# A change to a kernel

A Trainium2 kernel in raw Bass. Each change is traced through the code before it is run; then its result is given, and at the end why.

## The inputs

From the reference program:

~~~python
kernel_name = 'mk_seq_preln_d1_jaxref_r8_1f655e'
_drawn_inputs = setup_inputs
def setup_inputs(seed: int=0):
    np.random.seed(seed)
    _w = jnp.asarray
    def _L0_attn_setup():
        import jax, jax.numpy as jnp
        import numpy as np
        B, T, D, H = (4, 256, 128, 16)
        HD = D // H
        EPS = 1e-05
        NEG = 10000000000.0
        key = jax.random.key(seed)
        k1, k2, k3 = jax.random.split(key, 3)
        return {'target': jax.random.normal(k1, (B, T, D), dtype=jnp.float32), 'w_qkv': jax.random.normal(k2, (D, 3 * D), dtype=jnp.float32) * 0.02, 'w_proj': jax.random.normal(k3, (D, D), dtype=jnp.float32) * (0.02 / np.sqrt(24.0)), 'b_proj': jnp.zeros((D,), dtype=jnp.float32), 'ln_gamma': jnp.ones((D,), dtype=jnp.float32), 'ln_beta': jnp.zeros((D,), dtype=jnp.float32)}
    _L0_attn_in = _L0_attn_setup()
    def _L0_ffn_setup():
        import jax, jax.numpy as jnp
        import numpy as np
        D_MODEL = 128
        D_HIDDEN = 512
        NUM_BANKS = 16
        NUM_SELECTED = 2
        key = jax.random.key(seed)
        ks = jax.random.split(key, 7)
        s = 0.02
        return {'tensor': jax.random.normal(ks[0], (4, 128, D_MODEL), dtype=jnp.float32), 'Wr': jax.random.normal(ks[1], (D_MODEL, NUM_BANKS), dtype=jnp.float32) * s, 'br': jnp.zeros((NUM_BANKS,), dtype=jnp.float32), 'W1': jax.random.normal(ks[2], (NUM_BANKS, D_MODEL, D_HIDDEN), dtype=jnp.float32) * s, 'b1': jnp.zeros((NUM_BANKS, D_HIDDEN), dtype=jnp.float32), 'W2': jax.random.normal(ks[3], (NUM_BANKS, D_HIDDEN, D_MODEL), dtype=jnp.float32) * s, 'b2': jnp.zeros((NUM_BANKS, D_MODEL), dtype=jnp.float32)}
    _L0_ffn_in = _L0_ffn_setup()
    _d = {'L0_attn_target': _L0_attn_in['target'], 'L0_attn_w_qkv': _L0_attn_in['w_qkv'], 'L0_attn_w_proj': _L0_attn_in['w_proj'], 'L0_attn_b_proj': _L0_attn_in['b_proj'], 'L0_attn_ln_gamma': _L0_attn_in['ln_gamma'], 'L0_attn_ln_beta': _L0_attn_in['ln_beta'], 'L0_ffn_Wr': _L0_ffn_in['Wr'], 'L0_ffn_br': _L0_ffn_in['br'], 'L0_ffn_W1': _L0_ffn_in['W1'], 'L0_ffn_b1': _L0_ffn_in['b1'], 'L0_ffn_W2': _L0_ffn_in['W2'], 'L0_ffn_b2': _L0_ffn_in['b2']}
    _x0 = _d['L0_attn_target']
    _d['L0_attn_target'] = jax.random.normal(jax.random.fold_in(jax.random.key(seed), 1), (8, 512, 128), dtype=_x0.dtype)
    del _x0
    return _d
def setup_inputs(seed=0):
    import zlib
    import numpy as np
    out = dict(_drawn_inputs(seed))
    spreads = {'L0_attn_b_proj': (0.0, 0.1),
     'L0_attn_ln_gamma': (1.0, 0.2),
     'L0_attn_ln_beta': (0.0, 0.1),
     'L0_ffn_br': (0.0, 0.8),
     'L0_ffn_b1': (0.0, 0.8),
     'L0_ffn_b2': (0.0, 0.8)}
    factors = {'L0_attn_w_qkv': 8.0,
     'L0_attn_w_proj': 8.0,
     'L0_ffn_Wr': 7.653,
     'L0_ffn_W1': 8.0,
     'L0_ffn_W2': 8.0}
    for name, (base, spread) in spreads.items():
        noise = np.random.default_rng([zlib.crc32(name.encode()), seed]).standard_normal(out[name].shape)
        drawn = base * np.exp(spread * noise) if base else spread * noise
        out[name] = jnp.asarray(drawn.astype(out[name].dtype))
    for name, factor in factors.items():
        out[name] = (out[name] * factor).astype(out[name].dtype)
    return out
~~~

## The kernel

This version passes the check below. Parts that the changes do not touch are left out, as marked.

~~~python
from contextlib import ExitStack
import concourse.bass as bass
from concourse import mybir
F32 = mybir.dt.float32
BF16 = mybir.dt.bfloat16
I32 = mybir.dt.int32
U32 = mybir.dt.uint32
ALU = mybir.AluOpType
ACT = mybir.ActivationFunctionType
AX = mybir.AxisListType
P = 128
EPS = 1e-5
MASKED = -1e30
SKIP = 1 << 20
# ... lines 15 to 20 left out
EXTRA = {
# ... lines 22 to 33 left out
    (2, 3): [("SCATTER0", -2)],
    (2, 4): [("LN2N", -1), ("KOUT", 2), ("SCATTER1", -2)],
    (2, 5): [("X1", -1), ("STA", 2)],
    (2, 6): [("SCATTER2", -2)],
    (3, 0): [("LN3S", -1), ("SCATTER3", -2)],
    (3, 1): [("STORE1", -1), ("SCATTER4", -2)],
    (3, 2): [("LN3C", -1)],
    (3, 3): [("SCATTER5", -2)],
    (3, 4): [("LN3N", -1), ("SCATTER6", -2)],
    (3, 5): [("V", 1)],
    (3, 6): [("SCATTER7", -2)],
}
def moe_block(nc, x_in, w_qkv, w_proj, b_proj, gamma, beta, w_r, b_r, w1, b1, w2, b2, out):
    B, T, D = x_in.shape
    E, _, HID = w1.shape
    H, HD, G = 16, D // 16, 4
    HH = H // 2
    NT = T // P
    NS = H // G
    ROWS = T * B + P
    TILES = (2 * B * T + E * (P - 1)) // P
    TILES += TILES % 2
    HC = HID // P
    RW = D + 2
    KQ = 9 * HD
    MROW = 96
    SCALE = float(HD) ** -0.5
    assert D == P and NT == 4 and NS == 4 and B % 2 == 0
    routed = nc.dram_tensor("routed_rows", [E * ROWS + P, RW], F32).ap()
# ... lines 63 to 67 left out
    with ctx:
        def sb(name, shape, dt=F32):
            return ctx.enter_context(nc.sbuf_tensor(name, shape, dt))
        def sem(name):
            return ctx.enter_context(nc.semaphore(name))
# ... lines 73 to 75 left out
        before = sb("before", [P, P], BF16)
# ... lines 77 to 84 left out
        w_raw = sb("w_raw", [P, 3 * D])
        wq_p = sb("wq_p", [P, D])
        wk_p = sb("wk_p", [P, D])
        wp = sb("wp", [P, D])
        wr = sb("wr", [P, E])
        brb = sb("brb", [P, E])
# ... lines 91 to 99 stand in the diff
        parts = [sb(f"parts{i}", [P, 3, T], BF16) for i in range(2)]
        resid = sb("resid", [P, T])
        qs = sb("qs", [P, 2, H, T], BF16)
        ks = sb("ks", [P, 2, H, T], BF16)
# ... lines 104 to 111 left out
        on = [sb(f"on{i}", [P, NT, D]) for i in range(2)]
        aT = sb("aT", [P, T])
        xr = sb("xr", [P, NT, D])
        xnr = sb("xnr", [P, NT, D])
# ... lines 116 to 124 left out
        rows = [[sb(f"rows{i}{c}", [P, NT, RW]) for c in range(2)] for i in range(2)]
# ... lines 126 to 147 left out
        cum3 = sb("cum3", [P, E, E])
        cum = sb("cum", [P, E])
# ... lines 150 to 162 stand in the diff
        ydest = [sb(f"ydest{i}", [P, 1], U32) for i in range(2)]
        w2s = qs[:, :, :, :].rearrange("p a h t -> p (a h t)").bitcast(F32).rearrange("p (e c m) -> p e c m", e=E, c=HC)
        b2b = pr[:, 0:E * D].rearrange("p (e m) -> p e m", e=E)
        fin = ks[:, :, :, :].rearrange("p a h t -> p (a h t)").bitcast(F32).rearrange("p (n i c d) -> p n i c d", n=B, i=NT, c=2)
        OFF = [0, G * 512, G * 896, G * 1152]
        QN = [T - P * k for k in range(NT)]
        prob_of = [pr[:, OFF[k]:OFF[k] + G * QN[k]].rearrange("p (h q) -> p h q", h=G) for k in range(NT)]
        pU = ctx.enter_context(nc.psum_tensor("pU", [P, 2, 2, 512], F32))
        pS = ctx.enter_context(nc.psum_tensor("pS", [P, 2, 512], F32))
        pO = ctx.enter_context(nc.psum_tensor("pO", [P, 512], F32))
        pM = ctx.enter_context(nc.psum_tensor("pM", [P, 512], F32))
# ... lines 174 to 180 stand in the diff
        s_w1 = sem("w1_in")
        s_w2 = sem("w2_in")
        s_wperm = sem("q_k_weights_ordered")
        s_b1 = sem("b1_turned")
        s_x = [sem(f"x_in{i}") for i in range(2)]
        s_stat = [sem(f"ln{k}_stats") for k in range(3)]
        s_mv = [sem(f"ln{k}_mean_var") for k in range(3)]
        s_coef = [sem(f"ln{k}_coef") for k in range(3)]
        s_norm = [sem(f"ln{k}_normed") for k in range(3)]
# ... lines 190 to 199 left out
        s_qout = sem("q_parts_out")
        s_kout = sem("k_parts_out")
# ... lines 202 to 209 left out
        s_mr = [sem(f"maxima_in_stack{i}") for i in range(2)]
        s_s = sem("bank_scores")
# ... lines 212 to 227 left out
        s_r = sem("router_product")
        s_lg = sem("router_steps")
        s_le = sem("router_exp")
        s_cp = sem("prefix_product")
# ... lines 232 to 245 stand in the diff
        s_y = sem("y_product")
        s_yb = sem("y_bias")
# ... lines 248 to 250 left out
        s_fin = [sem(f"results_in{i}") for i in range(B)]
# ... lines 252 to 254 left out
        def due(n):
            return max(n, 0) if isinstance(n, int) else n
        def held(eng, n):
            if isinstance(n, int):
                return due(n)
            n = eng.to_reg(n)
            eng.wait_ge(s_const, 1)
            return n
# ... lines 263 to 288 left out
                    elif has(0):
                        do(name, i, g)
# ... lines 291 to 309 stand in the diff
                                 q_parts[q, i, half][None, :, :].to_broadcast([3, HD, HH * T])).then_inc(s_st[half], 16)
# ... lines 311 to 322 stand in the diff
                        sp.wait_ge(s_norm[0], held(sp, n + 1))
                        sp.dma_start(xn_store[n].rearrange("(i p) d -> p i d", p=P), xn[:, :, :]).then_inc(s_xout, 16)
                    elif name == "RELOAD":
# ... lines 326 to 328 left out
                        sp.dma_start(xr[:, :, :], x_in[n].rearrange("(i p) d -> p i d", p=P)).then_inc(s_re, 16)
                        sp.dma_start(xnr[:, :, :], xn_store[n].rearrange("(i p) d -> p i d", p=P)).then_inc(s_re, 16)
                    elif name == "QOUT":
# ... lines 332 to 334 left out
                        sp.dma_start(q_parts[pb].rearrange("i g d (h t) -> (g d h) i t", t=T), parts[0][:, :, :]).then_inc(s_qout, 16)
                    elif name == "KOUT":
                        n = b + k
                        sp.wait_ge(s_lo, held(sp, 2 * n + 2))
                        for half in range(2):
                            sp.dma_start(k_parts[pb, half].rearrange("j d (h t) -> (d h) j t", t=T),
                                         parts[1][64 * half:64 * half + 64, :, :]).then_inc(s_kout, 16)
# ... lines 342 to 345 left out
                    elif name == "M":
                        n1 = 4 * b + (4 + g - 1)
                        q, gm = (g - 1) % 2, (g - 1) % 4
                        pq = (pb + 1) % 2 if g else pb
                        sp.wait_ge(s_nmT, held(sp, n1 + 1))
                        if not isinstance(b, int) or n1 >= 2:
                            sp.wait_ge(s_mr[q], held(sp, 8 * (n1 - q)))
                        sp.dma_start(qs[MROW:MROW + 3, pq, G * gm:G * gm + G, :], nmT[q][:, :]).then_inc(s_mr[q], 16)
                    elif name == "STORE1":
                        n = b + k
                        sp.wait_ge(s_x1, held(sp, 2 * n + 2))
                        sp.dma_start(x1[:, 4 * n:4 * n + 4, :] if isinstance(n, int) else x1[:, bass.ds(4 * n, 4), :],
# ... lines 358 to 379 stand in the diff
                if not isinstance(t, int) or t >= XG:
                    sp.wait_ge(s_yg, held(sp, t - XG + 1))
                    sp.wait_ge(s_yi, held(sp, t - XG + 1))
                at = sp.value_load(table[0:1, 1, t:t + 1] if isinstance(t, int) else table[0:1, 1, bass.ds(t, 1)],
                                   min_val=0, max_val=E * ROWS)
                sp.dma_start(xg[q][:, :], routed[bass.ds(at, P), :]).then_inc(s_g[q], 16)
            for t in range(XG):
                load_rows(t, t)
            with sp.Fori(XG, TILES, XG) as t:
                for q in range(XG):
                    load_rows(t + q, q)
            for q in range(2):
                sp.wait_ge(s_ys[q], held(sp, 16 * TILES // 2))
# ... lines 393 to 398 left out
            sp.wait_ge(s_out, 16 * B)
        @block.gpsimd
        def _(pool):
            pool.memset(ident[:, :], 0.0).then_inc(s_pc, 1)
            pool.memset(maskneg[:, :, :], 0.0).then_inc(s_pc, 1)
            pool.memset(before[:, :], 1.0).then_inc(s_pc, 1)
            pool.memset(onesb[:, :], 1.0).then_inc(s_pc, 1)
            pool.memset(neg_half[:, :], -0.5).then_inc(s_pc, 1)
            pool.memset(upto[:, :, :], 1.0).then_inc(s_pc, 1)
            pool.iota(iota_i[:, 0:E], pattern=[[1, E]], base=0, channel_multiplier=0).then_inc(s_pc, 1)
            pool.iota(iota_i[:, E:2 * E], pattern=[[ROWS, E]], base=0, channel_multiplier=0).then_inc(s_pc, 1)
# ... lines 410 to 418 stand in the diff
                               pattern=[[0, 2], [-1, P]], channel_multiplier=1).then_inc(s_pc, 1)
            pool.affine_select(out=before[:, :], in_=before[:, :], compare_op=ALU.is_ge, fill=0.0, base=-1,
                               pattern=[[1, P]], channel_multiplier=-1).then_inc(s_pc, 1)
            pool.affine_select(out=upto[:, :, :], in_=upto[:, :, :], compare_op=ALU.is_ge, fill=0.0, base=0,
                               pattern=[[1, E], [-1, E]], channel_multiplier=0).then_inc(s_pc, 1)
            pool.tensor_copy(iota_e[:, :], iota_i[:, 0:E]).then_inc(s_pc, 1)
            pool.tensor_copy(region[:, :], iota_i[:, E:2 * E]).then_inc(s_pc, 1)
# ... lines 426 to 432 stand in the diff
                def do(name, k, g):
                    if name == "SPLIT":
# ... lines 435 to 450 left out
                    elif name in ("Q2", "K2"):
                        n, c = b + k, int(name == "K2")
                        pool.wait_ge(s_mid, held(pool, 2 * n + c + 1))
                        pool.tensor_tensor(parts[c][:, 2, :], resid[:, :], parts[c][:, 1, :], ALU.subtract).then_inc(s_lo, 1)
                    elif name in ("LN1C", "LN2C", "LN3C"):
                        n, j = b + k, int(name[2]) - 1
                        pool.wait_ge(s_mv[j], held(pool, n + 1))
                        pool.wait_ge(s_norm[j], held(pool, n))
                        pool.tensor_scalar(veps[:, j, :], mv[:, j, :, 1], EPS, None, ALU.add).then_inc(s_coef[j], 1)
                        pool.wait_ge(s_coef[j], held(pool, 4 * n + 1))
                        pool.tensor_tensor(rstd[:, j, :], veps[:, j, :], neg_half[:, :], ALU.pow).then_inc(s_coef[j], 1)
                        pool.wait_ge(s_coef[j], held(pool, 4 * n + 2))
# ... lines 463 to 468 stand in the diff
                        pool.tensor_tensor(xnr[:, :, :], xnr[:, :, :], bprojb[:, None, :].to_broadcast([P, NT, D]), ALU.add).then_inc(s_xb, 1)
                        pool.tensor_tensor(xr[:, :, :], xr[:, :, :], betab[:, None, :].to_broadcast([P, NT, D]), ALU.add).then_inc(s_xb, 1)
                    elif name == "X1":
                        n = b + k
                        pool.wait_ge(s_norm[1], held(pool, n + 1))
                        pool.tensor_tensor(z[:, :, :], z[:, :, :], gammab[:, None, :].to_broadcast([P, NT, D]), ALU.mult).then_inc(s_x1, 1)
                        pool.wait_ge(s_x1, held(pool, 2 * n + 1))
                        pool.wait_ge(s_xb, held(pool, 2 * n + 2))
                        pool.wait_ge(s_norm[2], held(pool, n))
                        pool.wait_ge(s_x1d, held(pool, 16 * n))
                        pool.tensor_tensor(x1w[:, :, :], z[:, :, :], xr[:, :, :], ALU.add).then_inc(s_x1, 1)
                    elif name.startswith("SCATTER"):
                        n, q = b + k, pb
                        pool.wait_ge(s_cs, held(pool, CS * n + 6))
                        pool.wait_ge(s_row, held(pool, n + 1))
                        i, c = divmod(int(name[-1]), 2)
                        pool.indirect_dma_start(
                            routed[:, :], bass.IndirectOffsetOnAxis(ap=dest[q][:, c, i:i + 1], axis=0),
                            rows[q][c][:, i, :], None).then_inc(s_sc[q], 16)
                walk(has, do)
            steps(pool, step)
            def store(t, q):
                pool.wait_ge(s_yg, held(pool, t + 1))
                pool.wait_ge(s_yi, held(pool, t + 1))
                pool.indirect_dma_start(results[:, :], bass.IndirectOffsetOnAxis(ap=ydest[q][:, 0:1], axis=0), yg[q][:, :], None,
                                        bounds_check=2 * B * T - 1, oob_is_err=False).then_inc(s_ys[q], 16)
            with pool.Fori(0, TILES, 2) as t:
                store(t, 0)
# ... lines 497 to 510 stand in the diff
                        slot, i = 4 * b + g, k
                        kb, h = ([(0, j) for j in range(4)] + [(1, j) for j in range(4)] + [(2, 0), (2, 2), (3, 0)])[i]
                        nh = [1, 1, 2, 4][kb]
                        if h == 0:
                            act.wait_ge(s_pv, due(4 * slot - 3 + kb))
                        act.wait_ge(s_s, 11 * slot + i + 1)
                        act.activation(prob_of[kb][:, h:h + nh, :],
                                       pS[:, (g + i) % 2, 0:nh * QN[kb]].rearrange("p (h q) -> p h q", h=nh),
                                       ACT.Exp, scale=SCALE).then_inc(s_e, 1)
                    elif name == "OE":
                        slot = 4 * b + (g - 1)
                        act.wait_ge(s_pv, 4 * slot + 4)
                        act.wait_ge(s_nt, due(slot))
                        act.copy(oT[:, :], pO[:, :]).then_inc(s_oT, 1)
                    elif name == "M":
                        n1, q = 4 * b + (4 + g - 1), (g - 1) % 2
                        act.wait_ge(s_mt, n1 + 1)
                        act.wait_ge(s_mr[q], due(8 * (n1 - q)))
                        act.copy(nmT[q][:, :], pMb[0:3 * G, 0:T]).then_inc(s_nmT, 1)
                    elif name == "X":
                        act.wait_ge(s_xt, n + 1)
                        act.wait_ge(s_vmm, due(n - 1))
                        act.copy(xnT[pb][:, :], pM[:, :]).then_inc(s_xnT, 1)
# ... lines 534 to 540 stand in the diff
                        act.wait_ge(s_res, 2 * n + c + 1)
                        act.copy(parts[c][:, 1, :], resid[:, :]).then_inc(s_mid, 1)
                    elif name == "V":
                        q = (pb + 1) % 2
                        act.wait_ge(s_vmm, n + 1)
                        act.wait_ge(s_pv, due(16 * (n - 1)))
                        act.copy(va[q][:, :, :, 0:HD], pM[:, :].rearrange("p (i h d) -> p i h d", i=NT, h=H)).then_inc(s_v, 1)
                    elif name == "LN1N":
                        act.wait_ge(s_xt, due(n))
                        act.wait_ge(s_xout, due(16 * n))
                        norm(0, n, xn, xin[pb])
                    elif name == "LN2N":
# ... lines 553 to 559 stand in the diff
                    elif name == "A":
                        act.wait_ge(s_at, n + 1)
                        act.wait_ge(s_pj, due(n))
# ... lines 563 to 584 stand in the diff
                if not isinstance(t, int) or t >= 2:
                    act.wait_ge(s_ys[q % 2], due(8 * (t - q % 2)))
                act.activation(yg[q % 2][:, :], yb[q % 2][:, :], ACT.Identity, scale=xg[q][:, D + 1:D + 2]).then_inc(s_yg, 1)
            act.wait_ge(s_tb, TB_END)
            tile(0, 0)
            for t in range(1, XG):
                tile(t, t)
                gate(t - 1, t - 1)
            with act.Fori(XG, TILES, XG) as t:
                for q in range(XG):
# ... lines 595 to 598 left out
        def _(pe):
# ... lines 600 to 613 left out
            def step(b, pb, has):
# ... lines 615 to 624 left out
                def do(name, k, g):
# ... lines 626 to 710 left out
                    elif name == "R":
# ... lines 712 to 715 left out
                        last.then_inc(s_r, 1)
                    elif name == "C":
                        pe.wait_ge(s_lg, LG * n + 11)
                        pe.wait_ge(*last_left(s_cs, CS * n + 2))
# ... lines 720 to 723 left out
                        for j in range(NT):
                            last = pe.matmul(pM[:, NT * E:(NT + 1) * E], onesb[:, :], hotb[:, j, :], start=False, stop=(j == NT - 1), skip_group_check=True)
                        last.then_inc(s_cp, 1)
                walk(has, do)
            steps(pe, step)
            pe.wait_ge(s_tb, TB_COLS)
            pe.wait_ge(*last_use[0])
            for j in range(2):
                last = pe.matmul(pM[0:1, j * P:(j + 1) * P], tv[:, 4 + j:5 + j], ident[:, :], start=True, stop=True)
            last.then_inc(s_tm, 1)
# ... lines 734 to 741 stand in the diff
                pe.transpose(pM[:, 0:P], xg[q][:, 0:D], ident[:, :]).then_inc(s_gt, 1)
            def first(t, q):
                pe.wait_ge(s_gT, t + 1)
                pe.wait_ge(s_wc, t + 1)
                if not isinstance(t, int) or t >= 2:
# ... lines 747 to 757 stand in the diff
                    pe.wait_ge(s_yb, due(t - 1))
                for c in range(HC):
                    last = pe.matmul(pS[:, q % 2, 0:D], hid[q % 2][:, c, :], w2s[:, bass.ds(e, 1), c, :].rearrange("p e m -> p (e m)"), start=(c == 0), stop=(c == HC - 1))
                last.then_inc(s_y, 1)
# ... lines 762 to 798 stand in the diff
                    if name == "U":
                        u, slot, q = k, 4 * b + (4 + g), g % 2
                        if u == 0:
                            dve.wait_ge(s_spl, due(4 * slot - 4))
# ... lines 803 to 805 left out
                        if kind == 0:
                            last = dve.tensor_reduce(nmax[q][:, 3, hs], pU[:, u % 2, :, :], AX.X, ALU.max, negate=True)
# ... lines 808 to 828 left out
                    elif name in ("LN1S", "LN2S", "LN3S"):
                        j = int(name[2]) - 1
                        if j == 0:
                            src = xin[pb]
                            dve.wait_ge(s_x[pb], due(8 * (n - pb) + 16))
# ... lines 834 to 839 left out
                        dve.wait_ge(s_mv[j], due(n))
# ... lines 841 to 843 left out
                        dve.wait_ge(s_coef[j], held(dve, 4 * n))
                        dve.wait_ge(s_stat[j], held(dve, n + 1))
# ... lines 846 to 851 stand in the diff
                        dve.wait_ge(s_x1, due(2 * n))
                        dve.tensor_tensor(z[:, :, :], pM[:, :].rearrange("p (i d) -> p i d", i=NT), xnr[:, :, :], ALU.add).then_inc(s_z, 1)
# ... lines 854 to 860 stand in the diff
                        dve.tensor_reduce(lmax[:, :], logit[:, :, :], AX.X, ALU.max, negate=True).then_inc(s_lg, 1)
                        dve.wait_ge(s_lg, a + 2)
                        dve.tensor_tensor(lsub[:, :, :], logit[:, :, :], lmax[:, :, None].to_broadcast([P, NT, E]), ALU.add).then_inc(s_lg, 1)
                    elif name == "TOP":
                        a = LG * n
                        dve.wait_ge(s_le, n + 1)
                        dve.tensor_reduce(psum_[:, :], pe_[:, :, :], AX.X, ALU.add).then_inc(s_lg, 1)
# ... lines 868 to 870 left out
                        dve.tensor_tensor(prob[:, :, :], pe_[:, :, :], prec[:, :, None].to_broadcast([P, NT, E]), ALU.mult).then_inc(s_lg, 1)
# ... lines 872 to 882 left out
                        for c in range(2):
                            last = dve.tensor_tensor(hot[:, c, :, :], iota_e[:, None, :].to_broadcast([P, NT, E]),
# ... lines 885 to 896 stand in the diff
                        dve.tensor_tensor(base[:, :], pM[:, NT * E:(NT + 1) * E], base[:, :], ALU.add).then_inc(s_cs, 1)
                        dve.wait_ge(s_cs, a + 2)
                        for c in range(2):
                            last = dve.tensor_tensor(picked[:, c, :, :], place[:, :, :], hot[:, c, :, :], ALU.mult)
                        last.then_inc(s_cs, 1)
# ... lines 902 to 908 stand in the diff
                            last = dve.tensor_scalar(rows[q][c][:, :, D], res_row[:, :], float(c), None, ALU.add)
# ... lines 910 to 915 stand in the diff
            link = [0]
            def chain(ins):
                link[0] += 1
                ins.then_inc(s_tb, 1)
                dve.wait_ge(s_tb, link[0])
            chain(dve.tensor_copy(pad_at[:, :], base[0:1, :]))
            assert link[0] == TB_PAD
            chain(dve.tensor_tensor(cnt[:, :], base[:, :], region[:, :], ALU.subtract))
            chain(dve.tensor_scalar(cnt_i[:, :], cnt[:, :], float(P - 1), None, ALU.add))
            chain(dve.tensor_scalar(nt_i[:, :], cnt_i[:, :], 7, None, ALU.arith_shift_right))
            chain(dve.tensor_copy(nt_f[:, :], nt_i[:, :]))
            chain(dve.tensor_tensor(cum3[:, :, :], upto[:, :, :], nt_f[:, None, :].to_broadcast([P, E, E]), ALU.mult))
            chain(dve.tensor_reduce(cum[:, :], cum3[:, :, :], AX.X, ALU.add))
            chain(dve.tensor_scalar(done[:, :], cum[:, :], tile_no[:, 0:1], None, ALU.is_le))
            chain(dve.tensor_reduce(tv[:, 0:1], done[:, :], AX.X, ALU.add))
            chain(dve.tensor_tensor(skipped[:, :], done[:, :], nt_f[:, :], ALU.mult))
            chain(dve.tensor_reduce(tv[:, 1:2], skipped[:, :], AX.X, ALU.add))
            chain(dve.tensor_tensor(tv[:, 2:3], tile_no[:, :], tv[:, 1:2], ALU.subtract))
            chain(dve.tensor_scalar(tv[:, 3:4], tv[:, 0:1], float(E), float(P), ALU.is_lt, ALU.mult))
            chain(dve.tensor_tensor(tv[:, 2:3], tv[:, 2:3], tv[:, 3:4], ALU.mult))
            chain(dve.tensor_scalar(tv[:, 4:5], tv[:, 0:1], float(E - 1), None, ALU.min))
# ... lines 937 to 988 stand in the diff
                dve.wait_ge(s_f1, n + 1)
                dve.wait_ge(s_x1d, 16 * B)
                dve.tensor_tensor(x1[:, NT * n:NT * n + NT, :], x1[:, NT * n:NT * n + NT, :], fin[:, n, :, 0, :], ALU.add).then_inc(s_f2, 1)
# ... lines 992 to 1007 left out
~~~

## The check

Each version is built for the chip and then run in the instruction-level simulator with its race detector on. The run must end, and the outputs must be finite and agree with the reference within bounds. A version can fail by a data race, a semaphore race, a deadlock, NaN or inf, wrong values, a read of memory that it has not written, or a refusal by the build. The simulator fills memory that was never written with NaN and refuses most reads of bytes that still belong to an earlier tile. The race detector takes semaphore waits and drains, with what follows from them, as order. Queue order serves between TensorE's matmuls and transposes, except in the row-tile case below; on another engine it does not order a compute instruction's write after an earlier compute instruction's read, whatever the distance. It also counts as data races, when nothing orders them, two engines on one PSUM bank and 32-partition quadrant, reads included; two matmuls from different row tiles of one tiling mode into one bank and quadrant; and two Pool instructions in which different Q7 cores both read or both write the same 16 partitions, the cores being counted from each operand's start partition. A wait on an engine's compute instruction covers its earlier compute instructions. Most reads of SBUF or PSUM bytes last written under another tensor's name are refused, padding included.

## Change 1, to the kernel above

~~~diff
--- before.py
+++ after.py
@@ -91,9 +91,8 @@
         gammab = sb("gammab", [P, D])
         betab = sb("betab", [P, D])
         bprojb = sb("bprojb", [P, D])
-        b1T = sb("b1T", [P, E * HC])
         b1row = sb("b1row", [E * HC, P])
-        w1s = sb("w1s", [P, E, HID])
+        w1s = sb("w1s", [P, E, HID + HC])
         xin = [sb(f"xin{i}", [P, NT, D]) for i in range(2)]
         xn = sb("xn", [P, NT, D])
         xnT = [sb(f"xnT{i}", [P, T]) for i in range(2)]
@@ -150,13 +149,16 @@
         done = sb("done", [P, E])
         skipped = sb("skipped", [P, E])
         tv = sb("tv", [P, 6])
+        table_f = sb("table_f", [1, 2, P])
         table = sb("table", [1, 2, P], I32)
         pad_at = sb("pad_at", [1, E], I32)
         pad_rows = sb("pad_rows", [P, RW])
         XG = 4
         xg = [sb(f"xg{i}", [P, RW]) for i in range(XG)]
         xgT = [sb(f"xgT{i}", [P, P]) for i in range(2)]
-        w1c = [parts[i][:, :, :].rearrange("p c t -> p (c t)").bitcast(F32)[:, 0:HID] for i in range(2)]
+        w1c = ([parts[i][:, :, :].rearrange("p c t -> p (c t)").bitcast(F32)[:, 0:HID + HC] for i in range(2)]
+               + [rows[i][0][:, :, :].rearrange("p i r -> p (i r)")[:, 0:HID + HC] for i in range(2)])
+        b2c = [buf[:, 0, :] for buf in (xr, xnr, z)] + [resid[:, 0:D]]
         hid = [xnT[i][:, :].rearrange("p (c s) -> p c s", c=HC) for i in range(2)]
         yb = [sb(f"yb{i}", [P, D]) for i in range(2)]
         yg = [sb(f"yg{i}", [P, D]) for i in range(2)]
@@ -174,7 +176,8 @@
         pMb = pM[:, :].bitcast(BF16)
         s_pc = sem("const_steps")
         s_const = sem("const_made")
-        s_dz = sem("stacks_zeroed")
+        s_zk = sem("k_stacks_padded")
+        s_zq = sem("q_stacks_padded")
         s_b1t = sem("b1_product")
         s_zero = sem("zeroed")
         s_w = sem("small_weights_in")
@@ -232,14 +235,16 @@
         s_cs = sem("place_steps")
         s_sc = [sem(f"scattered{i}") for i in range(2)]
         LG, CS, ST = 11, 7, 16 * 4
+        FREE = 16 * 2 * NT
         s_tb = sem("table_steps")
-        TB_PAD, TB_COLS, TB_END = 1, 16, 17
+        TB_PAD, TB_COLS, TB_END = 1, 16, 20
         s_tm = sem("table_product")
         s_pad = sem("padding_stored")
         s_g = [sem(f"rows_in{i}") for i in range(XG)]
         s_gt = sem("rows_turned")
         s_gT = sem("xgT_ready")
         s_wc = sem("w1_of_tile")
+        s_bc = sem("b2_of_tile")
         s_h = sem("hidden_product")
         s_ha = sem("hidden_act")
         s_hv = sem("hidden_act_vector")
@@ -291,19 +296,22 @@
         block = ctx.enter_context(nc.Block())
         @block.sync
         def _(sp):
-            w_cols = w_qkv
-            small = [(w_raw[:, :], w_cols), (wp[:, :], w_proj), (wr[:, :], w_r),
+            small = [(w_raw[:, :], w_qkv), (wp[:, :], w_proj), (wr[:, :], w_r),
                      (brb[:, :], b_r.partition_broadcast(P)), (gammab[:, :], gamma.partition_broadcast(P)),
                      (betab[:, :], beta.partition_broadcast(P)), (bprojb[:, :], b_proj.partition_broadcast(P)),
                      (b1row[:, :], b1.rearrange("e (c p) -> (e c) p", p=P))]
+            for n in range(2):
+                sp.dma_start(xin[n][:, :, :], x_in[n].rearrange("(i p) d -> p i d", p=P)).then_inc(s_x[n], 16)
             for dst, src in small:
                 sp.dma_start(dst, src).then_inc(s_w, 16)
-            sp.wait_ge(s_zero, 1)
             def stack(n, q, half):
                 sp.wait_ge(s_qout, held(sp, 16 * n + 16))
                 sp.wait_ge(s_kout, held(sp, 32 * n + 32))
                 sp.wait_ge(s_s, held(sp, 44 * (n - 2) + 22 * (half + 1)))
                 sp.wait_ge(s_st[half], held(sp, ST * n))
+                if isinstance(n, int) and n < 2:
+                    sp.wait_ge(s_zk, 2 * n + 2)
+                    sp.wait_ge(s_zq, n + 1)
                 heads = slice(HH * half, HH * half + HH)
                 for i in range(3):
                     sp.dma_start(qs[3 * HD * i:3 * HD * (i + 1), q, heads, :],
@@ -311,12 +319,22 @@
                 sp.dma_start(ks[0:KQ, q, heads, :],
                              k_parts[q, half].rearrange("j d n -> (j d) n")[None, :, :].to_broadcast([3, 3 * HD, HH * T]))\
                     .then_inc(s_st[half], 16)
+            def second_weights():
+                sp.wait_ge(s_s, 11 * NS * B)
+                for q in range(2):
+                    sp.wait_ge(s_mr[q], 16 * NS * B // 2)
+                for e in range(0, E, 4):
+                    sp.dma_start(w2s[:, e:e + 4, :, :].rearrange("p e c m -> p (e c) m"),
+                                 w2[e:e + 4].rearrange("e (c p) m -> p (e c) m", p=P)).then_inc(s_w2, 16)
             def step(b, pb, has):
+                if isinstance(b, int) and b == B:
+                    second_weights()
                 def do(name, k, g):
                     if name == "LOADX":
                         n, q = b + k, (pb + k) % 2
-                        if not isinstance(n, int) or n >= 2:
-                            sp.wait_ge(s_norm[0], held(sp, n - 1))
+                        if isinstance(n, int) and n < 2:
+                            return
+                        sp.wait_ge(s_norm[0], held(sp, n - 1))
                         sp.dma_start(xin[q][:, :, :], x_in[n].rearrange("(i p) d -> p i d", p=P)).then_inc(s_x[q], 16)
                     elif name == "X":
                         n = b + k
@@ -358,22 +376,16 @@
                                      x1w[:, :, :]).then_inc(s_x1d, 16)
                 walk(has, do)
             steps(sp, step)
-            sp.wait_ge(s_s, 11 * NS * B)
-            for q in range(2):
-                sp.wait_ge(s_mr[q], held(sp, 16 * NS * B // 2))
-            for e in range(0, E, 4):
-                sp.dma_start(w2s[:, e:e + 4, :, :].rearrange("p e c m -> p (e c) m"),
-                             w2[e:e + 4].rearrange("e (c p) m -> p (e c) m", p=P)).then_inc(s_w2, 16)
             sp.wait_ge(s_pv, 4 * NS * B)
             sp.dma_start(b2b, b2.rearrange("e m -> (e m)").partition_broadcast(P).rearrange("p (e m) -> p e m", e=E))\
                 .then_inc(s_w2, 16)
             sp.dma_start(routed[E * ROWS:E * ROWS + P, :], pad_rows[:, :]).then_inc(s_pad, 16)
             sp.wait_ge(s_tb, TB_PAD)
-            for e in range(E):
+            for e in range(0, E, 2):
                 at = sp.value_load(pad_at[0:1, e:e + 1], min_val=0, max_val=(e + 1) * ROWS - P)
                 sp.dma_start(routed[bass.ds(at, P), :], pad_rows[:, :]).then_inc(s_pad, 16)
             for q in range(2):
-                sp.wait_ge(s_sc[q], held(sp, 16 * 2 * NT * B // 2))
+                sp.wait_ge(s_sc[q], FREE * (B // 2 + 1))
             sp.wait_ge(s_pad, held(sp, 16 * (E + 1)))
             sp.wait_ge(s_tb, TB_END)
             def load_rows(t, q):
@@ -410,9 +422,9 @@
             pool.iota(iota_i[:, 2 * E:2 * E + NT], pattern=[[2 * P, NT]], base=0, channel_multiplier=2).then_inc(s_pc, 1)
             pool.iota(iota_i[:, 3 * E:3 * E + 1], pattern=[[0, 1]], base=0, channel_multiplier=1).then_inc(s_pc, 1)
             pool.memset(pad_rows[:, 0:D], 0.0).then_inc(s_pc, 1)
-            pool.memset(pad_rows[:, D:D + 1], float(SKIP)).then_inc(s_pc, 1)
-            pool.memset(pad_rows[:, D + 1:D + 2], 0.0).then_inc(s_pc, 1)
-            pool.wait_ge(s_pc, 13)
+            pool.memset(pad_rows[:, D:D + 1], float(SKIP)).then_inc(s_sc[0], FREE)
+            pool.memset(pad_rows[:, D + 1:D + 2], 0.0).then_inc(s_sc[1], FREE)
+            pool.wait_ge(s_pc, 11)
             pool.affine_select(out=ident[:, :], in_=ident[:, :], compare_op=ALU.not_equal, fill=1.0, base=0,
                                pattern=[[-1, P]], channel_multiplier=1).then_inc(s_pc, 1)
             pool.affine_select(out=maskneg[:, :, :], in_=maskneg[:, :, :], compare_op=ALU.is_ge, fill=MASKED, base=0,
@@ -426,7 +438,7 @@
             pool.tensor_copy(base[:, :], iota_i[:, E:2 * E]).then_inc(s_pc, 1)
             pool.tensor_copy(res_row[:, :], iota_i[:, 2 * E:2 * E + NT]).then_inc(s_pc, 1)
             pool.tensor_copy(tile_no[:, :], iota_i[:, 3 * E:3 * E + 1]).then_inc(s_pc, 1)
-            pool.wait_ge(s_pc, 22)
+            pool.wait_ge(s_pc, 20)
             pool.tensor_copy(identb[:, :], ident[:, :]).then_inc(s_const, 1)
             pool.wait_ge(s_const, 1)
             def step(b, pb, has):
@@ -463,6 +475,8 @@
                         pool.tensor_tensor(nmr0[:, j, :], mv[:, j, :, 0], rstd[:, j, :], ALU.mult).then_inc(s_coef[j], 1)
                         pool.wait_ge(s_coef[j], held(pool, 4 * n + 3))
                         pool.tensor_scalar(nmr[:, j, :], nmr0[:, j, :], -1.0, None, ALU.mult).then_inc(s_coef[j], 1)
+                        if j == 0 and isinstance(n, int) and n < 2:
+                            pool.memset(qs[64:P, n, :, :].rearrange("p h t -> p (h t)").bitcast(F32), 0.0).then_inc(s_zq, 1)
                     elif name == "XB":
                         n = b + k
                         pool.wait_ge(s_re, held(pool, 32 * n + 32))
@@ -497,14 +511,15 @@
                 store(t + 1, 1)
         @block.scalar
         def _(act):
-            for e in range(0, E, 4):
-                act.dma_start(w1s[:, e:e + 4, :], w1[e:e + 4].rearrange("e p h -> p e h")).then_inc(s_w1, 16)
             def norm(j, n, dst, src):
                 act.wait_ge(s_coef[j], 4 * n + 4)
                 for i in range(NT):
                     last = act.activation(dst[:, i, :], src[:, i, :], ACT.Identity, bias=nmr[:, j, i:i + 1], scale=rstd[:, j, i:i + 1])
                 last.then_inc(s_norm[j], 1)
             def step(b, pb, has):
+                if isinstance(b, int) and b == 0:
+                    for e in range(0, E, 4):
+                        act.dma_start(w1s[:, e:e + 4, 0:HID], w1[e:e + 4].rearrange("e p h -> p e h")).then_inc(s_w1, 16)
                 def do(name, k, g):
                     n = b + k if isinstance(k, int) else None
                     if name == "S":
@@ -534,7 +549,8 @@
                     elif name in ("Q", "K"):
                         c = int(name == "K")
                         act.wait_ge(s_qk, 2 * n + c + 1)
-                        act.wait_ge([s_qout, s_kout][c], due([16, 32][c] * n))
+                        parts_out, each = [(s_qout, 16), (s_kout, 32)][c]
+                        act.wait_ge(parts_out, due(each * n))
                         act.copy(parts[c][:, 0, :], pM[:, :]).then_inc(s_hi, 1)
                     elif name in ("Q2", "K2"):
                         c = int(name == "K2")
@@ -553,7 +569,7 @@
                         norm(1, n, z, z)
                     elif name == "LN3N":
                         q = (pb + 1) % 2
-                        act.wait_ge(s_sc[q], due(64 * (n - q)))
+                        act.wait_ge(s_sc[q], FREE + 64 * (n - q))
                         norm(2, n, rows[q][0][:, :, 0:D], x1w)
                         act.wait_ge(s_norm[2], n + 1)
                         act.copy(rows[q][1][:, :, 0:D], rows[q][0][:, :, 0:D]).then_inc(s_row, 1)
@@ -563,22 +579,24 @@
                         act.copy(aT[:, :], pM[:, :]).then_inc(s_aT, 1)
                     elif name == "T":
                         act.wait_ge(s_tt, n + 1)
-                        act.wait_ge(s_r, due(n))
                         act.copy(tT[:, :], pM[:, :]).then_inc(s_tT, 1)
                     elif name == "TOP":
                         act.wait_ge(s_lg, LG * n + 3)
                         act.activation(pe_[:, :, :], lsub[:, :, :], ACT.Exp).then_inc(s_le, 1)
                 walk(has, do)
             steps(act, step)
+            act.wait_ge(s_tb, TB_PAD)
+            for e in range(1, E, 2):
+                at = act.value_load(pad_at[0:1, e:e + 1], min_val=0, max_val=(e + 1) * ROWS - P)
+                act.dma_start(routed[bass.ds(at, P), :], pad_rows[:, :]).then_inc(s_pad, 16)
             act.wait_ge(s_b1, 1)
             def tile(t, q):
-                e = act.value_load(table[0:1, 0, t:t + 1] if isinstance(t, int) else table[0:1, 0, bass.ds(t, 1)], min_val=0, max_val=E - 1)
                 act.wait_ge(s_h, t + 1)
                 if not isinstance(t, int) or t >= 2:
                     act.wait_ge(s_y, due(t - 1))
-                for c in range(2):
-                    last = act.activation(hid[q % 2][:, c, :], pU[:, q % 2, 0, c * P:(c + 1) * P], ACT.Relu,
-                                          bias=b1T[:, bass.ds(e * HC + c, 1)])
+                for c in range(HC - 1):
+                    last = act.activation(hid[q % 2][:, c, :], pU[:, q % 2, c // 2, (c % 2) * P:(c % 2 + 1) * P], ACT.Relu,
+                                          bias=w1c[q][:, HID + c:HID + c + 1])
                 last.then_inc(s_ha, 1)
             def gate(t, q):
                 act.wait_ge(s_yb, t + 1)
@@ -734,8 +752,10 @@
             pe.wait_ge(s_tb, TB_END)
             pe.wait_ge(s_w1, 16 * 4)
             pe.wait_ge(s_w2, 16 * 5)
-            def expert(t):
-                return pe.value_load(table[0:1, 0, t:t + 1] if isinstance(t, int) else table[0:1, 0, bass.ds(t, 1)], min_val=0, max_val=E - 1)
+            def experts(t):
+                word = pe.value_load(table[0:1, 0, t:t + 1] if isinstance(t, int) else table[0:1, 0, bass.ds(t, 1)],
+                                     min_val=0, max_val=E ** 4 - 1)
+                return [(word // E ** j) % E for j in range(XG)]
             def turn_rows(t, q):
                 pe.wait_ge(s_g[q], due(4 * (t - q) + 16))
                 pe.wait_ge(s_gT, due(t))
@@ -747,11 +767,10 @@
                     pe.wait_ge(s_ha, due(t - 1))
                     pe.wait_ge(s_hv, due(t - 1))
                 for c in range(HC):
-                    last = pe.matmul(pU[:, q % 2, c // 2, (c % 2) * P:(c % 2 + 1) * P], w1c[q % 2][:, c * P:(c + 1) * P],
+                    last = pe.matmul(pU[:, q % 2, c // 2, (c % 2) * P:(c % 2 + 1) * P], w1c[q][:, c * P:(c + 1) * P],
                                      xgT[q % 2][:, :], start=True, stop=True)
                 last.then_inc(s_h, 1)
-            def second(t, q):
-                e = expert(t)
+            def second(t, q, e):
                 pe.wait_ge(s_ha, t + 1)
                 pe.wait_ge(s_hv, t + 1)
                 if not isinstance(t, int) or t >= 2:
@@ -762,37 +781,40 @@
             turn_rows(0, 0)
             first(0, 0)
             turn_rows(1, 1)
+            e = experts(0)
             for t in range(XG):
                 turn_rows(t + 2, (t + 2) % XG)
                 first(t + 1, (t + 1) % XG)
-                second(t, t)
+                second(t, t, e[t])
             with pe.Fori(XG, TILES - XG, XG) as t:
+                e = experts(t)
                 for q in range(XG):
                     turn_rows(t + (q + 2), (q + 2) % XG)
                     first(t + (q + 1), (q + 1) % XG)
-                    second(t + q, q)
+                    second(t + q, q, e[q])
+            e = experts(TILES - XG)
             for t in range(TILES - XG, TILES):
                 if t + 2 < TILES:
                     turn_rows(t + 2, (t + 2) % XG)
                 if t + 1 < TILES:
                     first(t + 1, (t + 1) % XG)
-                second(t, t % XG)
+                second(t, t % XG, e[t % XG])
         @block.vector
         def _(dve):
-            dve.memset(pO[:, :], 0.0)
             for tile_ in va:
                 dve.memset(tile_[:, :, :, HD:HD + 1], 1.0)
-            for stack in (qs, ks):
-                dve.memset(stack[64:P, :, :, :].rearrange("p a h t -> p (a h t)").bitcast(F32), 0.0).then_inc(s_dz, 1)
-            dve.wait_ge(s_dz, 2)
-            dve.memset(ks[MROW:MROW + 3, :, :, :].rearrange("p a h t -> p (a h t)"), 1.0).then_inc(s_zero, 1)
+            dve.memset(pO[:, :], 0.0).then_inc(s_zero, 1)
             dve.wait_ge(s_w, 16 * 8)
             for j, w in enumerate((wq_p, wk_p)):
                 dve.tensor_copy(w[:, :].rearrange("p (g d h) -> p g d h", g=2, d=HD),
                                 w_raw[:, j * D:(j + 1) * D].rearrange("p (g h d) -> p g d h", g=2, h=HH)).then_inc(s_wperm, 1)
             dve.wait_ge(s_b1t, 1)
-            dve.tensor_copy(b1T[:, :], pM[:, 0:E * HC]).then_inc(s_b1, 1)
+            dve.tensor_copy(w1s[:, :, HID:HID + HC], pM[:, 0:E * HC].rearrange("p (e c) -> p e c", e=E)).then_inc(s_b1, 1)
             dve.wait_ge(s_const, 1)
+            def pad_k(q):
+                dve.memset(ks[64:P, q, :, :].rearrange("p h t -> p (h t)").bitcast(F32), 0.0).then_inc(s_zk, 1)
+                dve.wait_ge(s_zk, 2 * q + 1)
+                dve.memset(ks[MROW:MROW + 3, q, :, :].rearrange("p h t -> p (h t)"), 1.0).then_inc(s_zk, 1)
             def step(b, pb, has):
                 def do(name, k, g):
                     n = b + k
@@ -846,6 +868,8 @@
                         for i in range(NT):
                             last = dve.bn_aggr(mv[:, j, i, :], stats[:, j, i, :])
                         last.then_inc(s_mv[j], 1)
+                        if j == 0 and isinstance(n, int) and n < 2:
+                            pad_k(n)
                     elif name == "PROJ":
                         dve.wait_ge(s_pj, n + 1)
                         dve.wait_ge(s_xb, 2 * n + 1)
@@ -854,7 +878,6 @@
                     elif name == "R":
                         a = LG * n
                         dve.wait_ge(s_r, n + 1)
-                        dve.wait_ge(s_cs, due(CS * n))
                         dve.tensor_tensor(logit[:, :, :], pM[:, 0:NT * E].rearrange("p (i e) -> p i e", i=NT),
                                           brb[:, None, :].to_broadcast([P, NT, E]), ALU.add).then_inc(s_lg, 1)
                         dve.wait_ge(s_lg, a + 1)
@@ -885,12 +908,10 @@
                                                      top_f[:, :, c:c + 1].to_broadcast([P, NT, E]), ALU.is_equal)
                         last.then_inc(s_lg, 1)
                         dve.wait_ge(s_lg, a + 10)
-                        dve.wait_ge(s_cp, due(n))
                         dve.tensor_tensor(hotb[:, :, :], hot[:, 0, :, :], hot[:, 1, :, :], ALU.add).then_inc(s_lg, 1)
                     elif name == "C":
                         a, q = CS * n, pb
                         dve.wait_ge(s_cp, n + 1)
-                        dve.wait_ge(s_cs, due(a))
                         dve.tensor_tensor(place[:, :, :], pM[:, 0:NT * E].rearrange("p (i e) -> p i e", i=NT),
                                           base[:, None, :].to_broadcast([P, NT, E]), ALU.add).then_inc(s_cs, 1)
                         dve.wait_ge(s_cs, a + 1)
@@ -902,7 +923,7 @@
                         dve.wait_ge(s_cs, a + 3)
                         dve.tensor_reduce(dest_f[:, :, :], picked[:, :, :, :], AX.X, ALU.add).then_inc(s_cs, 1)
                         dve.wait_ge(s_cs, a + 4)
-                        dve.wait_ge(s_sc[q], due(64 * (n - q)))
+                        dve.wait_ge(s_sc[q], FREE + 64 * (n - q))
                         dve.tensor_copy(dest[q][:, :, :], dest_f[:, :, :]).then_inc(s_cs, 1)
                         for c in range(2):
                             dve.tensor_copy(rows[q][c][:, :, D + 1], top_v[:, :, c])
@@ -910,6 +931,7 @@
                         last.then_inc(s_cs, 1)
                         dve.wait_ge(s_cs, a + 6)
                         dve.tensor_scalar(res_row[:, :], res_row[:, :], float(2 * T), None, ALU.add).then_inc(s_cs, 1)
+                        dve.wait_ge(s_cs, a + 7)
                 walk(has, do)
             steps(dve, step)
             dve.wait_ge(s_cs, CS * B)
@@ -937,52 +959,68 @@
             chain(dve.scalar_tensor_tensor(out=tv[:, 5:6], in0=tv[:, 0:1], scalar=float(ROWS), in1=tv[:, 2:3], op0=ALU.mult, op1=ALU.add))
             assert link[0] == TB_COLS
             dve.wait_ge(s_tm, 1)
-            chain(dve.tensor_copy(table[:, :, :], pM[0:1, 0:2 * P].rearrange("p (j t) -> p j t", j=2)))
+            chain(dve.tensor_copy(table_f[:, :, :], pM[0:1, 0:2 * P].rearrange("p (j t) -> p j t", j=2)))
+            for d in (1, 2):
+                n = P - d
+                chain(dve.scalar_tensor_tensor(out=table_f[:, 0, 0:n], in0=table_f[:, 0, d:P], scalar=float(E ** d),
+                                               in1=table_f[:, 0, 0:n], op0=ALU.mult, op1=ALU.add))
+            chain(dve.tensor_copy(table[:, :, :], table_f[:, :, :]))
             assert link[0] == TB_END
             dve.wait_ge(s_w2, 16 * 5)
             dve.wait_ge(s_w1, 16 * 4)
-            def expert(t):
-                return dve.value_load(table[0:1, 0, t:t + 1] if isinstance(t, int) else table[0:1, 0, bass.ds(t, 1)], min_val=0, max_val=E - 1)
-            def rows_T(t, q):
+            def experts(t):
+                word = dve.value_load(table[0:1, 0, t:t + 1] if isinstance(t, int) else table[0:1, 0, bass.ds(t, 1)],
+                                      min_val=0, max_val=E ** 4 - 1)
+                return [(word // E ** j) % E for j in range(XG)]
+            def rows_T(t, q, e):
                 dve.wait_ge(s_gt, t + 1)
                 if not isinstance(t, int) or t >= 2:
                     dve.wait_ge(s_h, due(t - 1))
                 dve.tensor_copy(xgT[q % 2][:, :], pM[:, 0:P]).then_inc(s_gT, 1)
-                dve.tensor_copy(w1c[q % 2][:, :], w1s[:, bass.ds(expert(t), 1), :].rearrange("p e h -> p (e h)")).then_inc(s_wc, 1)
-            def act_half(t, q, e):
+                if not isinstance(t, int) or t >= XG:
+                    dve.wait_ge(s_ha, due(t - XG + 1))
+                    dve.wait_ge(s_hv, due(t - XG + 1))
+                    dve.wait_ge(s_yb, due(t - XG + 1))
+                dve.tensor_copy(w1c[q][:, :], w1s[:, bass.ds(e, 1), :].rearrange("p e h -> p (e h)")).then_inc(s_wc, 1)
+                dve.tensor_copy(b2c[q], b2b[:, bass.ds(e, 1), :].rearrange("p e m -> p (e m)")).then_inc(s_bc, 1)
+            def act_last(t, q):
                 dve.wait_ge(s_h, t + 1)
                 if not isinstance(t, int) or t >= 2:
                     dve.wait_ge(s_y, due(t - 1))
-                for c in range(2, HC):
-                    last = dve.tensor_scalar(hid[q % 2][:, c, :], pU[:, q % 2, 1, (c - 2) * P:(c - 1) * P],
-                                             b1T[:, bass.ds(e * HC + c, 1)], 0.0, ALU.add, ALU.max)
-                last.then_inc(s_hv, 1)
-            def bias(t, q, e):
+                c = HC - 1
+                dve.tensor_scalar(hid[q % 2][:, c, :], pU[:, q % 2, c // 2, (c % 2) * P:(c % 2 + 1) * P],
+                                  w1c[q][:, HID + c:HID + c + 1], 0.0, ALU.add, ALU.max).then_inc(s_hv, 1)
+            def bias(t, q):
                 if not isinstance(t, int) or t >= 2:
                     dve.wait_ge(s_ys[q % 2], due(8 * (t - q % 2)))
                 dve.tensor_copy(ydest[q % 2][:, :], xg[q][:, D:D + 1]).then_inc(s_yi, 1)
                 dve.wait_ge(s_y, t + 1)
+                dve.wait_ge(s_bc, t + 1)
                 if not isinstance(t, int) or t >= 2:
                     dve.wait_ge(s_yg, due(t - 1))
-                dve.tensor_tensor(yb[q % 2][:, :], pS[:, q % 2, 0:D], b2b[:, bass.ds(e, 1), :].rearrange("p e m -> p (e m)"), ALU.add).then_inc(s_yb, 1)
-            rows_T(0, 0)
-            rows_T(1, 1)
-            act_half(0, 0, expert(0))
+                dve.tensor_tensor(yb[q % 2][:, :], pS[:, q % 2, 0:D], b2c[q], ALU.add).then_inc(s_yb, 1)
+            e = experts(0)
+            rows_T(0, 0, e[0])
+            rows_T(1, 1, e[1])
+            act_last(0, 0)
+            e = experts(2)
             for t in range(XG):
-                rows_T(t + 2, (t + 2) % XG)
-                act_half(t + 1, (t + 1) % XG, expert(t + 1))
-                bias(t, t, expert(t))
+                rows_T(t + 2, (t + 2) % XG, e[t])
+                act_last(t + 1, (t + 1) % XG)
+                bias(t, t)
             with dve.Fori(XG, TILES - XG, XG) as t:
+                e = experts(t + 2)
                 for q in range(XG):
-                    rows_T(t + (q + 2), (q + 2) % XG)
-                    act_half(t + (q + 1), (q + 1) % XG, expert(t + (q + 1)))
-                    bias(t + q, q, expert(t + q))
+                    rows_T(t + (q + 2), (q + 2) % XG, e[q])
+                    act_last(t + (q + 1), (q + 1) % XG)
+                    bias(t + q, q)
+            e = experts(TILES - XG + 2)
             for t in range(TILES - XG, TILES):
                 if t + 2 < TILES:
-                    rows_T(t + 2, (t + 2) % XG)
+                    rows_T(t + 2, (t + 2) % XG, e[t % XG])
                 if t + 1 < TILES:
-                    act_half(t + 1, (t + 1) % XG, expert(t + 1))
-                bias(t, t % XG, expert(t))
+                    act_last(t + 1, (t + 1) % XG)
+                bias(t, t % XG)
             for n in range(B):
                 dve.wait_ge(s_fin[n], 16)
                 dve.tensor_tensor(fin[:, n, :, 0, :], fin[:, n, :, 0, :], fin[:, n, :, 1, :], ALU.add).then_inc(s_f1, 1)
~~~

### Trace

1. Hunks in order.
- Buffers: `b1T` goes, `w1s` widens to `HID + HC` = 516 columns and holds the bias. `table_f` is new. `w1c` becomes four views (`parts[0..1]`, `rows[0..1][0]`), `b2c` four views (`xr`, `xnr`, `z`, `resid`).
- Semaphores: `s_dz` is replaced by `s_zk`, `s_zq`; `FREE` = 128; `TB_END` = 20; `s_bc` is new.
- SP: the first two `xin` loads move up, the `s_zero` wait goes, `stack` waits on `s_zk`/`s_zq`, `second_weights` moves into step B, SP pads even experts only, and the `s_sc` wait changes.
- Pool: two `pad_rows` memsets now increment `s_sc[0]`, `s_sc[1]` by `FREE`; the `s_pc` waits become 11 and 20; a `qs[64:P, n]` memset is added.
- ACT: the `w1` load moves into step 0, the `s_sc` wait gains `FREE`, the `s_r` wait goes, ACT pads odd experts, and `tile` covers `range(HC - 1)` chunks of `pU`.
- PE: `experts` unpacks four ids from one word; `first` uses `w1c[q]`.
- DVE: `pad_k`, three waits removed, `s_cs >= a + 7` added, table packing, `rows_T` fills `w1c[q]`/`b2c[q]`, and `act_last` covers chunk `HC - 1` only.

2. Do the `s_pc` counts agree? Thirteen increments minus the two redirected leave 11. Four `affine_select` and five copies bring 20. The wait at 20 is on later Pool instructions, so it covers the two `pad_rows` memsets, and `s_const` follows it. Both numbers match.

3. Do the `s_sc` values agree? Each batch scatters 8 times, 8 × 16 = 128 per batch on `s_sc[q]`. For n = 0, q = 0: `FREE + 0` = 128, met by the memset alone, since the first scatter waits on `s_cs >= 6`, which follows this DVE wait. For n = 2: 128 + 128 = 256, the memset plus batch 0. The final SP wait is 128 × 5 = 640 = 128 + 4 × 128. The arithmetic holds. The semaphore now takes a compute increment of 128 and DMA increments. The Trainium skill ("DMA: Bandwidth & Descriptors") asks for a dedicated DMA semaphore that is 0 at first DMA use; here it stands at 128. How the builder treats this is not in the printed lines, so it stays an open risk.

4. Are the stack paddings ordered before the stack loads? `pad_k(0)` gives `s_zk` 1 and 2, `pad_k(1)` gives 3 and 4; `stack` waits 2n + 2 = 2 and 4. `s_zq` reaches 1 and 2, waited as n + 1. KQ = 72, so the loads overlap partitions 64..71 of the memsets, and these waits order them. The `M` DMA into `qs[96:99]` waits `s_nmT`, which descends from PE work in left-out lines; that link cannot be traced from the printed code.

5. The removed waits `s_r`, `s_cs`, `s_cp`. The new `dve.wait_ge(s_cs, a + 7)` ends step C of batch n with all seven increments seen, which is the value `CS * (n + 1)` that the two removed `s_cs` waits asked for. The C step's `s_cp >= n + 1` precedes the next batch's TOP on DVE, covering the removed `s_cp` wait. The `tT` overwrite depends on `s_tt`, whose producer is left out.

6. Table counts and packing. `TB_COLS` = 16, then one copy, two packs and one copy give 20 = `TB_END`. Pack d = 1 makes e[t] + 16·e[t+1]; pack d = 2 adds 256 × (e[t+2] + 16·e[t+3]). The largest word is 65535, exact in fp32. `in0` reads ahead of the written position, and an op with two tensor inputs has no two-port mode, so ascending order gives old values. TILES = (8192 + 2032) // 128 = 79, rounded to 80; DVE's last read is `experts(78)`, inside 128 columns.

7. Padding count. SP issues 1 + 8 DMAs and ACT 8, so `s_pad` reaches 17 × 16 = `16 * (E + 1)`. ACT waits `s_tb >= TB_PAD` before reading `pad_at`. The total is the full count, so only all DMAs together meet it.

8. New aliases. `rows[i][0]` has 4 × 130 = 520 columns, enough for 516; `parts` has 768 fp32. `rows_T` waits `s_gt`, which follows `s_g`, which follows SP's `s_sc` wait at 640, so the scatters have finished reading `rows`. Reuse at t ≥ 4 waits `s_ha`, `s_hv`, `s_yb` at t − 3, which covers tile t − 4's readers. For t = 4 in DVE order, `bias(0)` and `act_last(0)` are issued earlier, so no cycle forms. `act` sees `w1c` through `s_h`, which follows `s_wc`. The views keep their tensors' names, and DVE writes them before any read.

9. PSUM banks of `pU` in the expert phase. `pU` is `[P, 2, 2, 512]` fp32, so each `pU[:, a, j, :]` is 2 KiB, one bank. HC = 4. PE writes chunk c to `pU[:, q % 2, c // 2, (c % 2) * P:...]`: chunks 0, 1 in bank (q%2, 0), chunks 2, 3 in bank (q%2, 1). Previously ACT read only j = 0 and DVE only j = 1.

10. Now ACT runs `for c in range(HC - 1)`: c = 2 reads `pU[:, q % 2, 1, 0:128]`. DVE's `act_last` has c = 3 and reads `pU[:, q % 2, 1, 128:256]`. Both lie in bank (q%2, 1), all 128 partitions, so all four quadrants. Is there an order between them? For t = 0, ACT waits `s_b1`, `s_tb >= TB_END` and `s_h >= 1`; DVE waits `s_h >= 1`. ACT has no wait on `s_hv`. DVE's `s_ha` wait sits in `rows_T` and only for t ≥ 4 at t − 3: before `act_last(1)` none applies, and before `act_last(41)` comes `rows_T(42)` with `s_ha >= 39`, tile 38. The `s_y` waits at t − 1 cover tile t − 2 only. Nothing orders tile t's ACT read against tile t's DVE read. The Trainium skill ("PSUM — Partial Sum Buffer") states that a ScalarE read and a VectorE read of one bank and quadrant collide even at disjoint columns, and the check counts this as a data race. It occurs on tile 0 and on every tile to 79.

11. Remaining places. The `w1` DMAs write `w1s[..., 0:HID]` and DVE writes `HID:HID + HC`, disjoint bytes, and `rows_T` follows the `s_w1` wait. `second_weights` waits `s_s >= 352` and both `s_mr` totals before overwriting `qs`; whether all contributing `M` steps precede step B depends on the left-out schedule. The `pO` memset now has no printed waiter on `s_zero`; PE's prologue is left out.

12. Weighing. The bank conflict of step 10 follows from printed lines alone and holds on every schedule, since both reads are released by the same `s_h` increment. The mixed use of `s_sc` (step 3) would be met earlier, but its refusal rests on unseen builder or detector behaviour, and the left-out links in steps 4, 5 and 11 are only possible faults. The forecast is a data race on bank `pU[:, 0, 1]` between ACT's chunk 2 and DVE's chunk 3 at the first expert tile.

Verdict before the run: it fails with a data race (chance of passing: 3 in 100).

### Result

The version failed with a data race.

~~~text
RaceCondition: Serialization hazard (Pool instruction with Q7 core 4 writing SBUF partitions 64-79 then Pool instruction with Q7 core 0 writing SBUF partitions 64-79): the earlier instruction is Pool instruction #32 and engine Pool is only synchronized with Pool instructions through #31 when the current instruction issues; two Q7 cores both reading, or both writing, the same 16 SBUF partitions at the same time can corrupt data and hang the Pool engine (seen on trn2 hardware). Make the Pool engine wait for the earlier instruction's completion before it issues the current one.
Earlier instruction:
I-886 :  PL TensorScalarPtr wait:S[ln0_coef]>=3 out=[dt.float32@nmr_set:[[12, 128], [1, 4]]] in=[dt.float32@nmr0_set:[[12, 128], [1, 4]], -1] op0=AluOpType.mult reverse0=False op1=AluOpType.bypass reverse1=False apply_transpose=False is_tensor_scalar_addr=False is_scalar_tensor_tensor=False is_tensor_tensor_scan=False negate_second_output=False  update:S[ln0_coef]++1
Current instruction:
I-887 :  PL Memset out=[dt.float32@qs_set+524288:[[8192, 64], [1, 4096]]] mode=Const constant=0  update:S[q_stacks_padded]++1
~~~

## Trying a fix

The message names Pool instruction #32, the last LN1C `tensor_scalar`, writing `nmr` on 128 partitions, where core 4 holds 64-79. I-887 is the added `qs[64:P, n]` memset; its cores count from partition 64, so core 0 writes 64-79. I-886 waits for `ln0_coef` 3, which proves only #31; nothing proves #32. A repair needs `s_coef[0]` at 4n + 4 before the memset. The slip recurs behind it: the next full-height Pool instruction gives 64-127 to cores 4-7, so Pool must also see `s_zq` at n + 1. Waits keep the padding on Pool and its range. Step 10's separate bank conflict remains in printed lines; placing ACT's chunks 0-2 in bank 0 and DVE's chunk 3 in bank 1 removes it without changing the split.

~~~diff
--- before.py
+++ after.py
@@ -477,5 +477,7 @@
                         pool.tensor_scalar(nmr[:, j, :], nmr0[:, j, :], -1.0, None, ALU.mult).then_inc(s_coef[j], 1)
                         if j == 0 and isinstance(n, int) and n < 2:
+                            pool.wait_ge(s_coef[0], 4 * n + 4)
                             pool.memset(qs[64:P, n, :, :].rearrange("p h t -> p (h t)").bitcast(F32), 0.0).then_inc(s_zq, 1)
+                            pool.wait_ge(s_zq, n + 1)
                     elif name == "XB":
                         n = b + k
@@ -596,5 +598,5 @@
                     act.wait_ge(s_y, due(t - 1))
                 for c in range(HC - 1):
-                    last = act.activation(hid[q % 2][:, c, :], pU[:, q % 2, c // 2, (c % 2) * P:(c % 2 + 1) * P], ACT.Relu,
+                    last = act.activation(hid[q % 2][:, c, :], pU[:, q % 2, 0, c * P:(c + 1) * P], ACT.Relu,
                                           bias=w1c[q][:, HID + c:HID + c + 1])
                 last.then_inc(s_ha, 1)
@@ -768,5 +770,5 @@
                     pe.wait_ge(s_hv, due(t - 1))
                 for c in range(HC):
-                    last = pe.matmul(pU[:, q % 2, c // 2, (c % 2) * P:(c % 2 + 1) * P], w1c[q][:, c * P:(c + 1) * P],
+                    last = pe.matmul(pU[:, q % 2, c // 3, (c % 3) * P:(c % 3 + 1) * P], w1c[q][:, c * P:(c + 1) * P],
                                      xgT[q % 2][:, :], start=True, stop=True)
                 last.then_inc(s_h, 1)
@@ -989,5 +991,5 @@
                     dve.wait_ge(s_y, due(t - 1))
                 c = HC - 1
-                dve.tensor_scalar(hid[q % 2][:, c, :], pU[:, q % 2, c // 2, (c % 2) * P:(c % 2 + 1) * P],
+                dve.tensor_scalar(hid[q % 2][:, c, :], pU[:, q % 2, 1, 0:P],
                                   w1c[q][:, HID + c:HID + c + 1], 0.0, ALU.add, ALU.max).then_inc(s_hv, 1)
             def bias(t, q):
~~~

Both Pool waits count increments already issued, four per batch on `s_coef[0]` and one on `s_zq`, so neither can deadlock. Three chunks fill 384 of bank 0's 512 columns, and each matmul starts its own group, so no sum is lost. PE still waits for both `s_ha` and `s_hv` before reuse. The left-out PE prologue, the schedule around `second_weights` and the register arithmetic in `experts` could still hide a fault; a pass is likelier than not. Chance of passing: 77 in 100.

The patched version stopped with an error in the simulator.

~~~text
RuntimeError: Attempt to update semaphore #170 scattered0 in software dma but it must start at 0 and instead its value is 128
~~~

### A second try, on top of the first

The Pool message is gone, so its cause was right; a fault that it hid now shows. The run stopped before step 10's reads could be judged. Semaphore #170, `scattered0`, is `s_sc[0]`. The `pad_rows` memset of column D adds `FREE` = 16 × 2 × 4 = 128, before the first SCATTER, a software DMA, updates it; that DMA demands a start at 0. This is the risk left open in step 3. The memset of column D + 1 does the same to `s_sc[1]`. Both must count on `s_pc` again, making its waits 13 and 22. The waits in LN3N and C must lose the 128, and SP's last must be 128 × 4 = 512. Changing only the memsets would leave batch 0 waiting for 128 forever.

~~~diff
--- before.py
+++ after.py
@@ -386,5 +386,5 @@
                 sp.dma_start(routed[bass.ds(at, P), :], pad_rows[:, :]).then_inc(s_pad, 16)
             for q in range(2):
-                sp.wait_ge(s_sc[q], FREE * (B // 2 + 1))
+                sp.wait_ge(s_sc[q], FREE * (B // 2))
             sp.wait_ge(s_pad, held(sp, 16 * (E + 1)))
             sp.wait_ge(s_tb, TB_END)
@@ -423,7 +423,7 @@
             pool.iota(iota_i[:, 3 * E:3 * E + 1], pattern=[[0, 1]], base=0, channel_multiplier=1).then_inc(s_pc, 1)
             pool.memset(pad_rows[:, 0:D], 0.0).then_inc(s_pc, 1)
-            pool.memset(pad_rows[:, D:D + 1], float(SKIP)).then_inc(s_sc[0], FREE)
-            pool.memset(pad_rows[:, D + 1:D + 2], 0.0).then_inc(s_sc[1], FREE)
-            pool.wait_ge(s_pc, 11)
+            pool.memset(pad_rows[:, D:D + 1], float(SKIP)).then_inc(s_pc, 1)
+            pool.memset(pad_rows[:, D + 1:D + 2], 0.0).then_inc(s_pc, 1)
+            pool.wait_ge(s_pc, 13)
             pool.affine_select(out=ident[:, :], in_=ident[:, :], compare_op=ALU.not_equal, fill=1.0, base=0,
                                pattern=[[-1, P]], channel_multiplier=1).then_inc(s_pc, 1)
@@ -439,5 +439,5 @@
             pool.tensor_copy(res_row[:, :], iota_i[:, 2 * E:2 * E + NT]).then_inc(s_pc, 1)
             pool.tensor_copy(tile_no[:, :], iota_i[:, 3 * E:3 * E + 1]).then_inc(s_pc, 1)
-            pool.wait_ge(s_pc, 20)
+            pool.wait_ge(s_pc, 22)
             pool.tensor_copy(identb[:, :], ident[:, :]).then_inc(s_const, 1)
             pool.wait_ge(s_const, 1)
@@ -572,5 +572,5 @@
                     elif name == "LN3N":
                         q = (pb + 1) % 2
-                        act.wait_ge(s_sc[q], FREE + 64 * (n - q))
+                        act.wait_ge(s_sc[q], due(64 * (n - q)))
                         norm(2, n, rows[q][0][:, :, 0:D], x1w)
                         act.wait_ge(s_norm[2], n + 1)
@@ -926,5 +926,5 @@
                         dve.tensor_reduce(dest_f[:, :, :], picked[:, :, :, :], AX.X, ALU.add).then_inc(s_cs, 1)
                         dve.wait_ge(s_cs, a + 4)
-                        dve.wait_ge(s_sc[q], FREE + 64 * (n - q))
+                        dve.wait_ge(s_sc[q], due(64 * (n - q)))
                         dve.tensor_copy(dest[q][:, :, :], dest_f[:, :, :]).then_inc(s_cs, 1)
                         for c in range(2):
~~~

No compute instruction now touches `s_sc`, so each scatter semaphore starts at 0. Its waits are 0 for n = q, 128 two batches later and 512 at the end, equal to four batches of eight scatters. The 13 and 22 match Pool's increments. The expert phase has still not run: the unpacked ids, the reused buffers and `s_pad`, which SP and ACT now share, may hide another fault. The count arithmetic itself weighs little. Chance of passing: 77 in 100.

The patched version passed the check.

The run confirms that the patched version, which was not run on a chip, meets the check. It cures both reported faults: Pool's waits order the cores, and the scatter semaphores start at 0. The bank split was tested only together with the `s_sc` edits, so neither is proven alone. Given up are the preset `FREE` and any overlap of the `qs` memset with its Pool neighbours; the ACT/DVE split of three chunks and one stays.

## Why change 1 failed

The check's statement decides the first fault: different Q7 cores writing the same 16 partitions need a wait or an explicit drain between them, even for different tensors. VectorE used to pad `qs`. The Trainium skill ("GPSIMD Engine Reference") states that consecutive Pool instructions are no barrier between cores; the message reports corruption and hangs on trn2. For the second, the simulator applies the rule cited in step 3; counting the memsets on `s_pc` had kept it.

The trace in hindsight. The forecast outcome, a data race, was reached by a wrong cause. Step 4 checked the `qs` memset against the stack loads and `M`, never against its Pool neighbour `nmr`. Step 12 is false at "at the first expert tile": the first race is in batch 0's `LN1C`. Step 3's open risk proved real: the build accepted the preset `s_sc`, and the simulator refused it in the first try's run, before the expert phase. Step 10's bank conflict follows from the code, but no run reached it; the patched version removes it by moving chunk 2 to bank 0. Steps 4, 5 and 11 leaned on left-out lines, and the pass of the patched version shows no fault there.

To carry over. When a change adds a Pool compute instruction whose operands start at another partition than those of Pool instructions before or after it, count the Q7 cores from each operand's start partition. Where different cores would both read or both write the same 16 partitions, check for a completion wait or an explicit drain between the two instructions, even when the tensors differ. When it lets a compute instruction increment a semaphore that a software DMA also updates, move that increment to another semaphore, so that the DMA's is dedicated and still 0 at the first DMA.
